# A change to a kernel

A Trainium2 kernel in raw Bass. Each change is traced through the code before it is run; then its result is given, and at the end why.

## The inputs

The reference program's inputs, by name, type and shape:

~~~text
x: float32 [8, 512, 256]
cond_256: float32 [8, 64]
cond_64: float32 [8, 64]
mask_SxS_bk1: bool [512, 512]
L0_cond_Wq: float32 [256, 256]
L0_cond_Wk: float32 [256, 256]
L0_cond_Wv: float32 [256, 256]
L0_cond_Wo: float32 [256, 256]
L0_cond_rms_scale: float32 [256]
L0_cond_Wc: float32 [512, 64]
L0_cond_bc: float32 [512]
L1_cond_rms_w: float32 [256]
L1_cond_wg_W: float32 [256, 8]
L1_cond_wg_b: float32 [8]
L1_cond_gg_W: float32 [64, 8]
L1_cond_gg_b: float32 [8]
L1_cond_W1: float32 [8, 256, 512]
L1_cond_b1: float32 [8, 512]
L1_cond_W2: float32 [8, 512, 512]
L1_cond_b2: float32 [8, 512]
L1_cond_W3: float32 [8, 512, 256]
L1_cond_b3: float32 [8, 256]
L2_cond_input_basis: float32 [64, 256]
L2_cond_mode_to_rank: float32 [64, 64]
L2_cond_output_basis: float32 [64, 256]
L3_cond_q_right: float32 [4, 64]
L3_cond_spectral_gate: float32 [1, 1, 1, 64]
~~~

## The kernel

This version passes the check below. Parts that the changes do not touch are left out, as marked.

~~~python
import numpy as np
from contextlib import ExitStack
import concourse.bass as bass
import concourse.mybir as mybir
F32 = mybir.dt.float32
F32R = mybir.dt.float32r
BF16 = mybir.dt.bfloat16
U8 = mybir.dt.uint8
I32 = mybir.dt.int32
U32 = mybir.dt.uint32
ALU = mybir.AluOpType
ACT = mybir.ActivationFunctionType
AX = mybir.AxisListType
P = 128
B, S, E = 8, 512, 256
H = 16
D = E // H
C = 64
NX = 8
M = 512
KT = E // P
ST = S // P
NT = B * ST
GH = 4
NG = H // GH
GROUPS = B * NG
PARTS = 3
FIRST_SENDS = ((0, 2, 4), (1, 3), (5,)), ((1,), (), (4,))
FIRST_KEY_SENDS = ((0, 0),), ((5, 0), (2, 1), (3, 1))
PAIRS = [(0, 0), (1, 0), (0, 1), (1, 1), (0, 2), (2, 0)]
KQ = len(PAIRS) * D
STACK_STEPS = 3
MASKED = -7.0 * 2.0 ** 125
SHIFTS = 2
FLOOR = -1.0e38
TW = 256
TT = TW // P
TOPK = 2
NTILES = B * S * TOPK // TW + NX - 1
REGION = B * S + TW
NULL_ROW = NX * REGION
LOST_ROW = NULL_ROW + TW
RW = E + 2
KB = 64
BETA = 3
HT = M // P
CW = 512
NS, NL, NY, ROWS_FIRST = 7, 4, 3, 5
QD = E // 4
W_COLS = ((0, KT * M), (KT * M, (KT + HT) * M), ((KT + HT) * M, (KT + HT) * M + HT * E))
W_ALL = W_COLS[2][1]
B_ALL = 2 * HT + E
CHUNKS = NX * W_ALL // CW
CHUNK_BUFFERS = 3
WARM = 12
MATRIX_PAUSE = 0
KNOWN = B - 2
EARLY = (KNOWN * S * TOPK - NX * (TW - 1)) // TW
LATE = NTILES - EARLY
assert EARLY % 2 == 0
HALVES = EARLY // 2, (LATE + 1) // 2
TABLE_PARTS = 5
class Signal:
    def __init__(self, sem, events, step=1):
        self.sem, self.value, n = sem, {}, 0
        for event in events:
            n += step
            self.value[event] = n
    def at(self, event):
        return self.sem, self.value[event]
class Count:
    def __init__(self, sem, stages):
        self.sem, self.value, self.n, total = sem, {}, 0, 0
        for stage, steps in stages:
            total += steps
            self.value[stage] = total
    def at(self, stage, before=0):
        return self.sem, self.value[stage] - before
class Queue:
    def __init__(self, engine):
        self.engine, self.seen = engine, {}
    def wait_ge(self, sem, value):
        if value > self.seen.get(sem.name, 0):
            self.seen[sem.name] = value
            self.engine.wait_ge(sem, value)
def chain(b, out):
# ... lines 87 to 89 left out
    for st in range(ST):
# ... lines 91 to 93 left out
    for _ in range({KNOWN - 1: 11, KNOWN: 16, B - 1: 6}.get(b, 8)):
        yield
    for st in range(ST):
# ... lines 97 to 99 left out
    for _ in range({KNOWN - 1: 3, B - 1: 10}.get(b, 5)):
# ... lines 101 to 105 left out
    for st in range(ST):
# ... lines 107 to 109 left out
    for _ in range(4):
# ... lines 111 to 114 left out
    for _ in range(7 if b == B - 1 else 2):
        yield
    for step in ("gate_max", "gate_exp", "gate_norm"):
        out.append((step, b))
        for _ in range(1 if step == "gate_exp" else apart):
# ... lines 120 to 122 left out
        for _ in range(apart):
# ... lines 124 to 131 left out
    for _ in range(4 if b == KNOWN - 1 else 6):
# ... lines 133 to 140 left out
    for _ in range(2):
        yield
        out.extend(tables[:1])
        del tables[:1]
    for k in range(TOPK):
# ... lines 146 to 152 left out
        for st in range(ST):
            out.append(("scatter", b, k, st))
            if st % 2:
                yield
                out.extend(tables[:1])
                del tables[:1]
def matrices(out):
# ... lines 160 to 198 left out
def attention_order(out):
    def project_steps(b):
        return [("project", b, qk, half) for qk in range(2) for half in range(2)]
    def value_steps(b):
        steps = [("project_v", b, st) for st in range(ST)]
        for n in reversed(range(STACK_STEPS if b else 0)):
            steps.insert(n + 1, ("stack", b, n))
        return steps
    def finish_steps(b):
        return [("project_o", b, st) for st in range(ST)] + [("chain", b)]
    chains, todo, rests, parted = [], [], [], []
    def work_off():
        step = todo.pop(0)
        if step[0] == "chain":
            chains.append(chain(step[1], out))
        else:
            out.append(step)
            if step[0] == "project":
                rests.append(("rest",) + step[1:])
        if todo and todo[0][0] == "stack":
            work_off()
    for half in range(2):
        for qk in range(2):
            step = ("project", 0, qk, half)
            if (qk, half) == (1, 0):
                out.append(("masks", 0))
            out.extend((step, ("rest",) + step[1:]))
            if qk:
                out.append(("send_key", half, 0))
            out.append(("part",) + step[1:])
        out.append(("send_key", half, 1))
        for qk, part in ((0, 0), (0, 1), (1, 0), (0, 2), (1, 2)):
            out.append(("send", qk, half, part))
    out.extend((("masks", 1), ("constants",)))
    for i in range(GROUPS + 3):
        b = i // NG
        if i % NG == 0 and b + 1 < B:
            todo[:0] = project_steps(b + 1) if b else sum(zip(project_steps(1), value_steps(0)), ())
        if i % NG == 2 and b + 1 < B:
            todo += value_steps(b + 1)
        if i == 2:
            todo += [("prepare",), ("modulation",)]
        for k in range(ST):
            if i % NG == 2 and k == 2 and 0 <= b - 1 < B - 1:
                todo += finish_steps(b - 1)
            g, kt = (i - 2, k - 2) if k > 1 else (i - 3, ST - 2 + k)
            for n in range(GH):
                if i < GROUPS:
                    out.append(("row", i, n, k))
                if k == 0 and n == 0 and 0 <= i - 1 < GROUPS:
                    out.append(("split_maxima", i - 1))
                if 0 <= i - 2 < GROUPS:
                    out.append(("col", i - 2, k, n))
                    if k % 2 == 0 and n == 2:
                        out.append(("clear", i - 2, k, 0))
                if (i, k, n) == (GROUPS + 2, 0, 2):
                    for m in range(HT):
                        out.append(("layer1", 0, m))
                if n == 2 and k % 2 == 0 and 0 <= g < GROUPS:
                    out.append(("weigh", g, kt))
                    out.append(("weigh", g, kt + 1))
                if n == 0 and rests:
                    step = rests.pop(0)
                    out.append(step)
                    parted.append(("part",) + step[1:])
                if n == 2 and parted:
                    out.append(parted.pop(0))
                if 0 <= i - 3 < GROUPS:
                    if (k, n) == (1, 1):
                        out.append(("normalise", i - 3))
                    elif (k, n) == (1, 3):
                        out.append(("divide", i - 3))
                    elif (k, n) == (2, 0) and i % 2 == 0:
                        out.append(("turn_back", i - 3))
                if (i < GROUPS or i < GROUPS + 2 and n % 2) and chains and next(chains[0], chains) is chains:
                    chains.pop(0)
            if k == 1 and 0 <= i - 1 < GROUPS:
                out.append(("maxima_rows", i - 1))
            n, step = divmod((i - 1) * ST + k, 2)
            for name, c in ((("store_chunk", n - 2), ("split_chunk", n - 1), ("fetch_chunk", n)), ())[step]:
                if 0 <= c < CHUNKS:
                    out.append((name, c))
            if k == 3 and i == GROUPS - NG // 2:
                out.append(("first_weights",))
            if (i, k) == (GROUPS, 1):
                out.append(("near",))
                for j in range(2):
                    out.extend((("fetch_rows", j), ("fetch_biases", j)))
                out.append(("fetch_rows", 2))
                for layer in range(3):
                    out.append(("fetch_weights", layer, 0))
            if (i, k) == (GROUPS + 1, 2):
                out.append(("turn", 0))
            if (i, k) == (GROUPS + 1, 3):
                out.append(("stacks",))
                for layer in range(3):
                    out.append(("fetch_weights", layer, 1))
            for _ in range(2 if i < 2 or len(todo) > 12 else 1):
                if todo:
                    work_off()
    out.extend(todo)
    return chains
def expert_order(out, side, later):
    def fetch(layer, j):
        if j < NTILES:
            out.append(("fetch_weights", layer, j))
    def fetch_rows(j):
        if j < NTILES:
            out.extend((("fetch_rows", j), ("fetch_biases", j)))
    def add_output(j, tt):
        if j >= 0:
            out.append(("add", j, tt))
    def small_step(matrix):
        if next(later, out) is out and matrix:
            next(side, out)
    out.extend((("experts", "transfers"), ("fetch_biases", 2)))
    for j in range(3, ROWS_FIRST):
        fetch_rows(j)
    out.append(("quaternions",))
    fetch(0, 2)
    for j in range(NTILES):
        for m in range(HT):
            out.append(("layer2", j, m))
            small_step(m % 2 == 0)
            if (j, m) == (0, 1):
                out.extend((("experts", "engines"), ("turn", 1)))
        fetch(1, j + 2)
        add_output(j - 1, TT - 1)
# ... lines 327 to 341 left out
    add_output(NTILES - 1, TT - 1)
    assert next(side, out) is out and next(later, out) is out
    for pair in range(1, B // 2 + 1):
        for step in ("ranked", "mixed"):
            if pair < B // 2:
                out.append((step, pair))
        if pair > 1:
            out.extend((("combined", 2 * pair - 2), ("combined", 2 * pair - 1)))
def final_order(out):
    for b in range(NL):
# ... lines 352 to 354 left out
    for b in range(B):
        for k in range(KT if b + 1 < B else 0):
            out.append(("turn_x2", b + 1, k))
        for st in range(ST):
# ... lines 359 to 361 left out
        out.append(("store", b))
def stages(order, name):
    return [tuple(at) for step, *at in order if step == name]
def build(nc, d, out):
    with ExitStack() as ctx:
        _build(nc, ctx, d, out)
def _build(nc, ctx, d, out):
    V, A, G, T = nc.vector, nc.scalar, nc.gpsimd, nc.tensor
# ... lines 370 to 372 left out
    class Writer:
        def __init__(self):
            self.order = first
        def append(self, step):
            self.order.append(step)
        def extend(self, steps):
            self.order.extend(steps)
    writer = Writer()
    def piece_by_piece():
        for _ in range(MATRIX_PAUSE):
            yield
        for _ in pieces:
            writer.extend(side)
            side.clear()
            yield
        writer.extend(side)
        side.clear()
    def later(chains):
        for rest in chains:
            yield from rest
        for st in range(ST):
            writer.append(("project_o", B - 1, st))
            yield
        yield from chain(B - 1, writer)
    chains = attention_order(writer)
    writer.order = second
    expert_order(writer, piece_by_piece(), later(chains))
    final_order(third)
    order = first + second + third
    phase = ExitStack()
    def sb(name, shape, dt=F32):
        return phase.enter_context(nc.sbuf_tensor(name, shape, dt))
    def lasting(name, shape, dt=F32):
        return ctx.enter_context(nc.sbuf_tensor(name, shape, dt))
    bank = [ctx.enter_context(nc.psum_tensor(f"bank{i}", [P, 512], F32)) for i in range(8)]
# ... lines 408 to 416 left out
    with nc.sbuf_tensor("stacks0", [P, 2, H, S], BF16) as stacks0:
        pass
    w0 = lasting("w0", [P, W_ALL // CW, 2, CW], F32R)
    with ExitStack() as before:
        x2T = [before.enter_context(nc.sbuf_tensor(f"x2T{i}", [P, KT, S], F32)) for i in range(2)]
        fin = [before.enter_context(nc.sbuf_tensor(f"fin{i}", [P, ST, E], F32)) for i in range(2)]
        x2b = [before.enter_context(nc.sbuf_tensor(f"x2b{i}", [P, ST, E], F32)) for i in range(NL)]
# ... lines 424 to 458 left out
    wv = sb("wv", [P, KT, E])
    xT = [sb(f"xT{i}", [P, KT, S]) for i in range(2)]
# ... lines 461 to 466 left out
    vaug = [sb(f"vaug{i}", [P, ST, H, D + 1]) for i in range(2)]
# ... lines 468 to 482 left out
    def tile_buffers(i):
        return ([sb(f"rowsT{i}_{n}", [P, KT, TW], F32R) for n in range(2)], [sb(f"hid1_{i}_{n}", [P, HT, TW], F32R) for n in range(2)],
                [sb(f"hid2_{i}_{n}", [P, HT, TW], F32R) for n in range(2)])
# ... lines 486 to 488 left out
    w = [w0, sb("w1", [P, W_ALL // CW, 2, CW], F32R)]
    rowsT, hid1, hid2 = zip(first_tile_buffers, tile_buffers(1))
    yout = [sb(f"yout{i}", [P, TT, E]) for i in range(NY)]
    biases += [biases1] + [sb(f"biases{i}", [P, B_ALL]) for i in range(2, NS)]
# ... lines 493 to 502 left out
    ab_hi, ab_lo = ([a[:, 2 * KT * S + n * KT * E:2 * KT * S + (n + 1) * KT * E] for a in w_flat] for n in range(2))
    x_dram, xT_dram = d["x"], d["xT"]
    split_dram = nc.dram_tensor("split_parts", (B, 2, PARTS, H // 8 * P, S), BF16, kind="Internal").ap()
    modulation_dram = nc.dram_tensor("modulations", (B, 2 * E), F32, kind="Internal").ap()
    x2_dram = nc.dram_tensor("x2", (B * S + TW, E), F32, kind="Internal").ap()
    split_weights = nc.dram_tensor("split_weights", (NX, P, W_ALL // CW, 2, CW), U32, kind="Internal").ap()
    routed = nc.dram_tensor("routed", (LOST_ROW + P, RW), F32, kind="Internal").ap()
    def sem(name):
        return ctx.enter_context(nc.semaphore(name))
    def signal(name, events, step=1):
        return Signal(sem(name), events, step)
    def of(name):
        return stages(order, name)
    projects, rows_at, cols_at = of("project"), of("row"), of("col")
    b_st = [(b, st) for b in range(B) for st in range(ST)]
    projected = signal("projected", projects)
    v_projected = signal("v_projected", of("project_v"))
    modulated = signal("modulated", of("modulation"))
    row_scored = signal("row_scored", rows_at)
    col_scored = signal("col_scored", cols_at)
    weighed = signal("weighed", of("weigh"))
    max_turned = signal("max_turned", of("maxima_rows"))
# ... lines 525 to 527 left out
    counted = signal("counted", of("place"))
    side_pe = Signal(sem("side_products"), [s for s in order if s[0] in ("gram", "eliminate", "mixed", "combined")])
    rows_turned = signal("rows_turned", of("turn"))
    multiplied = [signal(f"multiplied{n}", of(f"layer{n}")) for n in (1, 2, 3)]
# ... lines 532 to 534 left out
    middle = signal("middle", projects)
    v_ready = signal("v_ready", of("project_v"))
    shifts = signal("shifts", of("modulation"))
    max_rows = signal("max_rows", of("maxima_rows"))
    exped = signal("exped", cols_at)
    o_ready = signal("o_ready", of("project_o"))
    x1T_ready = signal("x1T_ready", of("turn_x1"))
# ... lines 542 to 546 left out
    rows_high = signal("rows_high", of("turn"))
    rectified = signal("rectified", [(n, *at) for s, *at in order for n in (1, 2) if s == f"layer{n}"])
    y_scaled = signal("y_scaled", of("layer3"))
    x2T_whole = signal("x2T_whole", of("turn_x2"))
    x2T_high = signal("x2T_high", of("turn_x2"))
    ab_high = signal("ab_high", [(b,) for b in range(B)])
    rests = signal("rests", of("rest"))
    gains = signal("gains", of("modulation"))
    max_found = signal("max_found", rows_at)
    cleared = signal("cleared", of("clear"))
    normal = Count(sem("normal"), [(at, 3 + at[0] % 2) for at in of("normalise")])
    squares = Signal(sem("squares"), [s for s in order if s[0] in ("square_o", "square_x1")])
    scaled = signal("scaled", of("scale"))
    PICKS = {"gate_max": 1, "gate_norm": 2, "pick": 2, "picked": 2, "index": 1}
    gate_dve = Count(sem("gate_dve"), [(s, PICKS[s[0]]) for s in order if s[0] in PICKS])
    masks_made = sem("masks_made")
    prepared = sem("prepared")
    TABLE = 4, 7, 3, 4, 6
    tables = Count(sem("tables"), [(s, TABLE[s[2]] + ((0, 0, 0, 0, 5), (1, 1, 0, 0, 0))[s[1]][s[2]]) for s in order if s[0] == "table"])
    MATRIX = {"gram": 2, "eliminate": 3, "norm": 3, "unit": 1,
              "gate_quat": 1, "right": 4, "left": 2, "spread": 4, "basis_copy": 1, "basis_quat": 5, "basis_done": 1,
              "ranked": 1, "combined": 1}
    ROOT = (1,) + (4,) * BETA
    ORTHOGONAL = (2,) + ROOT[1:] + (3, 3)
    def matrix_steps(s):
        if s[0] in ("orthogonalise", "root"):
            return ORTHOGONAL[s[1]] if s[0] == "orthogonalise" else ROOT[s[2]]
        return MATRIX[s[0]] - (s[0] == "left" and s[2] == 0)
    matrix = Count(sem("matrix"), [(s, matrix_steps(s)) for s in order if s[0] in (*MATRIX, "orthogonalise", "root")])
    rows_split = signal("rows_split", of("turn"))
    hidden_low = signal("hidden_low", [(n, *at) for s, *at in order for n in (1, 2) if s == f"layer{n}"])
    y_biased = signal("y_biased", of("layer3"))
    x2T_low = signal("x2T_low", of("turn_x2"))
# ... lines 580 to 586 left out
    CHOICE = {"logits": 2, "gate_max": 1, "gate_norm": 1, "pick": 3, "picked": 2, "count": 1, "ranks": 7, "slot": 1, "index": 3,
              "weight": 1}
    gate_pool = Count(sem("gate_pool"), [(s, CHOICE[s[0]] - 2 * (s[0] in ("pick", "picked") and s[2] > 0) + 2 * (s == ("ranks", B - 1))) for s in order if s[0] in CHOICE and s[0::2] != ("weight", 0)])
    w_high = signal("w_high", of("split_chunk"))
    w_low = signal("w_low", of("split_chunk"))
    ROOTED = {"shift_rows": ST, "residual": 2 + 4 * BETA, "normalised": ST, "root_x1": 2 + 4 * BETA}
    rooted = Count(sem("rooted"), [(s, ROOTED[s[0]]) for s in order if s[0] in ROOTED])
    dma_w = [sem(f"dma_weights{i}") for i in range(2)]
    dma_wv, dma_masks = sem("dma_value_weights"), [sem(f"dma_masks{i}") for i in range(2)]
# ... lines 596 to 600 left out
    dma_first = [sem(f"dma_first{i}") for i in range(2)]
    dma_mrow = [sem(f"dma_mrow{i}") for i in range(2)]
    dma_modulations = sem("dma_modulations")
    dma_gain = [sem(f"dma_gain{i}") for i in range(2)]
    dma_x1 = sem("dma_residual")
    dma_scatter = [sem(f"dma_scatter{i}") for i in range(TOPK)]
    dma_ends = sem("dma_ends")
    dma_chunk = [sem(f"dma_chunk{i}") for i in range(CHUNK_BUFFERS)]
    dma_split = [sem(f"dma_split{i}") for i in range(CHUNK_BUFFERS)]
    dma_layer = [[sem(f"dma_layer{n}_{i}") for i in range(2)] for n in range(3)]
    dma_biases = [sem(f"dma_biases{i}") for i in range(NS)]
    dma_rows = [sem(f"dma_rows{i}") for i in range(NS)]
    dma_add = sem("dma_add")
    dma_quat = sem("dma_quat")
    dma_x2 = [sem(f"dma_x2_{i}") for i in range(NL)]
    dma_out = [sem(f"dma_out{i}") for i in range(2)]
    CONSTANTS = 23
    MASKS = 4
    CHANGED = 2 * NTILES
    N_ENDS = NX
    N_SMALL, N_COND, N_WO, N_QUAT = 9, 4, 2 * GH, 7
    PREPARED = 1 + KT + 3
    misc_stages = ("project", "project_v", "modulation", "maxima_rows", "project_o", "turn_x1", "gate", "place", "gram",
                   "eliminate", "turn", "mixed", "combined", "turn_x2")
    misc_users = [s for s in order if s[0] in misc_stages]
    misc_place = {s: n for n, s in enumerate(misc_users)}
    col_place = {at: n for n, at in enumerate(cols_at)}
    row_place = {at: n for n, at in enumerate(rows_at)}
    project_place = {at: n for n, at in enumerate(projects)}
    hidden_users = [s for s in order if s[0] in ("layer1", "layer2", "last")]
    hidden_place = {s: n for n, s in enumerate(hidden_users)}
    outs_place = {at: n for n, at in enumerate(of("layer3"))}
    def evicted(step):
        name, *at = step
        at = tuple(at)
        if name in ("gram", "eliminate", "combined"):
            return matrix.at(step, 1 if name == "gram" else 0)
        return {"project": rests, "project_v": v_ready, "modulation": gains, "maxima_rows": max_rows, "project_o": o_ready,
                "turn_x1": x1T_ready, "gate": logits_ready, "place": ranks_ready, "mixed": mixed_ready, "turn": rows_split,
                "turn_x2": x2T_whole, "last": summed}[name].at(at)
    def misc_bank(step):
        n = misc_place[step]
        return bank[6 + n % 2], n >= 2 and evicted(misc_users[n - 2])
    def hidden_bank(step):
        n = hidden_place[step]
        if n < 4:
            return bank[n], False
        name, *at = hidden_users[n - 4]
        freed = summed.at(tuple(at)) if name == "last" else rectified.at((int(name[-1]), *at))
        return bank[n % 4], freed
    LAST_GROUP = GROUPS - 1
    def chunk_stored(c):
        return dma_split[c % CHUNK_BUFFERS], 16 * (c // CHUNK_BUFFERS + 1)
    def layer_loaded(layer, j):
        return dma_layer[layer][j % 2], 16 * (j // 2 + 1 + (j % 2 == 0))
    def biases_loaded(j):
        return dma_biases[j % NS], 16 * (j // NS + 1)
    def weights_of(j, layer, a, b):
        chunk, first = divmod(W_COLS[layer][0] + a, CW)
        return [w[j % 2][:, chunk, n, first:first + b - a] for n in range(2)]
    def last_product(layer, j):
        return multiplied[layer].at((j, (HT, HT, TT)[layer] - 1))
    def stacks_loaded(queue, b, half):
        if b == 0:
            queue.wait_ge(dma_first[half], 2 * 16 * len(PAIRS))
        else:
            for qk in range(2):
                queue.wait_ge(dma_stack[qk], 16 * len(PAIRS) * b)
    def first_rows(qk, half, part, r):
        assert PAIRS[r][qk] == part
        return ((qst, kst)[qk][0][r:KQ:len(PAIRS), half * (H // 2):(half + 1) * (H // 2), :], parts[qk][:, half, part, :])
    def last_col(b):
        return col_scored.at((b * NG + NG - 1, ST - 1, GH - 1))
    def weighed_all(gi):
        return weighed.at((gi, ST - 1))
# ... lines 676 to 678 left out
    def wide(a):
        return a.unsqueeze(2).to_broadcast([P, ST, NX])
    oh, eq = (gt[:, 4], gt[:, 5]), gt[:, 3]
    def serial(queue, count):
        def step(op, *args, **kw):
            if count.n:
                queue.wait_ge(count.sem, count.n)
            op(*args, **kw).then_inc(count.sem, 1)
            count.n += 1
        return step
    def first_guess(step, O, y, v):
        step(O.tensor_scalar, y.bitcast(I32), v.bitcast(I32), -0.5, float(0x5f3759df), ALU.mult, ALU.add)
    def better_guess(step, O, y, v, tmp):
        step(O.tensor_tensor, tmp, y, y, ALU.mult)
        step(O.tensor_tensor, tmp, tmp, v, ALU.mult)
        step(O.tensor_scalar, tmp, tmp, -0.5, 1.5, ALU.mult, ALU.add)
        step(O.tensor_tensor, y, y, tmp, ALU.mult)
    def inverse_rms(step, O, sums):
        step(O.tensor_scalar, sums[:, 1], sums[:, 0], 1.0 / E, 1e-6, ALU.mult, ALU.add)
        first_guess(step, O, sums[:, 3], sums[:, 1])
        for _ in range(BETA):
            better_guess(step, O, sums[:, 3], sums[:, 1], sums[:, 2])
    def projections_over(queue):
        queue.wait_ge(*v_projected.at((B - 1, ST - 1)))
        queue.wait_ge(*lows.at(projects[-1]))
        for qk in range(2):
            queue.wait_ge(dma_parts[qk], 32 * (B - 1))
    def stacks_over(queue):
        queue.wait_ge(*last_col(B - 1))
        queue.wait_ge(*max_found.at((LAST_GROUP, GH - 1, ST - 1)))
        queue.wait_ge(*max_turned.at((LAST_GROUP,)))
        queue.wait_ge(*cleared.at((LAST_GROUP, 2, 0)))
    def attention_over(queue):
        queue.wait_ge(*max_found.at((LAST_GROUP, GH - 1, ST - 1)))
        queue.wait_ge(*weighed_all(LAST_GROUP))
        queue.wait_ge(*normal.at((LAST_GROUP,)))
        for c in range(CHUNKS - CHUNK_BUFFERS, CHUNKS):
            queue.wait_ge(*chunk_stored(c))
    def sync_program(engine):
        sp = Queue(engine)
        start = nc.sync.dma_start
        def load_x(b):
            if b >= 2:
                sp.wait_ge(*v_projected.at((b - 2, ST - 1)))
            start(xT[b % 2][:, :, :], xT_dram[:, b * S:(b + 1) * S].rearrange("(k p) s -> p k s", p=P)).then_inc(dma_x[b % 2], 16)
        def load_gain(b):
            if b >= 2:
                sp.wait_ge(*rooted.at(("normalised", b - 2)))
            sp.wait_ge(dma_modulations, 16)
            start(gain_shift[b % 2][:, :], modulation_dram[b:b + 1].to_broadcast([P, 2 * E])).then_inc(dma_gain[b % 2], 16)
        def load_xin(b):
            if b >= 2:
                sp.wait_ge(*rooted.at(("normalised", b - 2)))
            start(xin[b % 2][:, :, :], x_dram[b * S:(b + 1) * S, :].rearrange("(j p) e -> p j e", p=P)).then_inc(dma_xin[b % 2], 16)
# ... lines 733 to 736 left out
        load_x(1)
        start(wv[:, :, :], d["WvT"].rearrange("(k p) e -> p k e", p=P)).then_inc(dma_wv, 16)
        start(mask8[:, 1], d["maskT"].rearrange("(j p) t -> p j t", p=P)).then_inc(dma_masks[1], 16)
        for step in order:
            name, *at = step
            if name == "send":
                qk, half, part = at
                sp.wait_ge(*(high, middle, lows)[part].at((0, qk, half)))
                for r in FIRST_SENDS[qk][part]:
                    start(*first_rows(qk, half, part, r)).then_inc(dma_first[half], 16)
            elif name == "part" and at[0]:
                b, qk, half = at
                sp.wait_ge(*lows.at((b, qk, half)))
                start(split_dram[b, qk][:, half * P:(half + 1) * P, :].rearrange("n p s -> p n s"),
                      parts[qk][:, half]).then_inc(dma_parts[qk], 16)
            elif name == "stack":
                b, n = at
                for qk in range(2):
                    sp.wait_ge(dma_parts[qk], 32 * b)
                    if b >= 2:
                        sp.wait_ge(*last_col(b - 2))
                    for r in range(n, len(PAIRS), STACK_STEPS):
                        start((qst, kst)[qk][b % 2][r:KQ:len(PAIRS), :, :].rearrange("d (a h) s -> d a (h s)", a=2),
                              split_dram[b, qk, PAIRS[r][qk]].rearrange("(a d h) s -> d a (h s)", a=2, d=D)).then_inc(dma_stack[qk], 16)
            elif name == "project_v":
                b, st = at
                if st == ST - 1 and b + 2 < B:
                    load_x(b + 2)
            elif name == "constants":
                start(condw[:, 0], d["condT"]).then_inc(dma_cond, 16)
                start(wc[0:C], d["WcT"]).then_inc(dma_cond, 16)
# ... lines 768 to 818 left out
            elif name == "project_o":
                b, st = at
                if b == 0 and st < 2:
                    load_gain(st)
            elif name == "shift_rows":
# ... lines 824 to 892 left out
    def tensor_program(engine):
        pe = Queue(engine)
        def take(bank_and_signal):
            ps, freed = bank_and_signal
            if freed:
                pe.wait_ge(*freed)
            return ps
        def products(ps, weights, factors):
            for k, (w, x) in enumerate(zip(weights, factors)):
                for n, (p, q) in enumerate(((0, 0), (0, 1), (1, 0))):
                    product = T.matmul(ps, w[p], x[q], start=(k == 0 and n == 0), stop=(k == len(weights) - 1 and n == 2))
            return product
        def side_stage(step):
            name, *at = step
            if name == "gram":
                ps = take(misc_bank(step))
                pe.wait_ge(dma_small, 16 * N_SMALL)
                T.matmul(ps[0:KB, 0:KB], raw[:, 0], raw[:, 0], start=True, stop=True).then_inc(side_pe.sem, 1)
            elif name == "eliminate":
                j, = at
                ps = take(misc_bank(step))
                pe.wait_ge(ident_made, 2)
                pe.wait_ge(*matrix.at(("eliminate", j - 1) if j else ("gram",)))
# ... lines 916 to 918 left out
            elif name == "mixed":
                pair, = at
                ps = take(misc_bank(step))
                pe.wait_ge(*matrix.at(("ranked", pair)))
                T.matmul(ps[:, 0:E], mtrT[:, :], rcob[pair % 2][:, 0], start=True, stop=True).then_inc(side_pe.sem, 1)
            elif name == "combined":
                b, = at
                ps = take(misc_bank(step))
                pe.wait_ge(*mixed_ready.at((b // 2,)))
                pe.wait_ge(padded, 2)
                pe.wait_ge(dma_quat, 16 * N_QUAT)
                for k in range(KT):
                    product = T.matmul(ps[:, k * E:(k + 1) * E], basis[:, b % 2, k * P:(k + 1) * P], rcob[b // 2 % 2][:, 1],
                                       start=True, stop=True)
                product.then_inc(side_pe.sem, 1)
        pe.wait_ge(ident_made, 2)
        for _ in range(WARM):
            T.matmul(bank[0][:, 0:P], ident[:, :], ident[:, :], start=True, stop=True)
        for step in order:
            name, *at = step
            if name == "project":
                b, qk, half = at
                ps = take(misc_bank(step))
                pe.wait_ge(dma_w[qk], 16)
                pe.wait_ge(dma_x[b % 2], 16 * (b // 2 + 1))
                for k in range(KT):
                    product = T.matmul(ps[:, :], wqk[:, qk, k, half * P:(half + 1) * P], xT[b % 2][:, k, :],
                                       start=(k == 0), stop=(k == KT - 1))
                product.then_inc(projected.sem, 1)
            elif name == "project_v":
                b, st = at
                ps = take(misc_bank(step))
                pe.wait_ge(dma_wv, 16)
                for k in range(KT):
                    product = T.matmul(ps[:, 0:E], xT[b % 2][:, k, st * P:(st + 1) * P], wv[:, k, :],
                                       start=(k == 0), stop=(k == KT - 1))
                product.then_inc(v_projected.sem, 1)
            elif name == "modulation":
                ps = take(misc_bank(step))
                pe.wait_ge(prepared, PREPARED)
                pe.wait_ge(dma_cond, 16 * N_COND)
                pe.wait_ge(constants_made, CONSTANTS)
                T.matmul(ps[0:B, :], condS[:, :], wc, start=True, stop=True).then_inc(modulated.sem, 1)
            elif name == "row":
                gi, hh, st = at
                b, h = gi // NG, gi % NG * GH + hh
                n = row_place[gi, hh, st]
                if n >= 3:
                    pe.wait_ge(*max_found.at(rows_at[n - 3]))
                stacks_loaded(pe, b, h // (H // 2))
                T.matmul(bank[n % 3][:, :], qst[b % 2][0:KQ, h, st * P:(st + 1) * P], kst[b % 2][0:KQ, h, :],
                         start=True, stop=True).then_inc(row_scored.sem, 1)
            elif name == "col":
                gi, kt, hh = at
                b, h = gi // NG, gi % NG * GH + hh
                n = col_place[gi, kt, hh]
                ps = bank[3 + n % 2]
                if n >= 2:
                    pe.wait_ge(*exped.at(cols_at[n - 2]))
                pe.wait_ge(dma_mrow[gi % 2], 16 * (gi // 2 + 1))
                pe.wait_ge(constants_made, CONSTANTS)
                limit = (gi, kt, hh) in cleared.value
                product = T.matmul(ps[:, :], kst[b % 2][0:KQ + SHIFTS, h, kt * P:(kt + 1) * P], qst[b % 2][0:KQ + SHIFTS, h, :],
                                   start=True, stop=limit)
                if not limit:
                    pe.wait_ge(masks_made, MASKS)
                    product = T.matmul(ps[:, :], identb[:, :], mneg[:, 1, kt, :], start=False, stop=True)
                product.then_inc(col_scored.sem, 1)
            elif name == "weigh":
                gi, kt = at
                b = gi // NG
                if kt == 0 and gi:
                    pe.wait_ge(*normal.at((gi - 1,), 2 + (gi - 1) % 2))
                pe.wait_ge(masks_made, MASKS)
                pe.wait_ge(*v_ready.at((b, ST - 1)))
                pe.wait_ge(constants_made, CONSTANTS)
                pe.wait_ge(*exped.at((gi, kt - kt % 2 + 1, GH - 1)))
                if kt % 2 == 0:
                    pe.wait_ge(*cleared.at((gi, kt, 0)))
                for hh in range(GH):
                    h = gi % NG * GH + hh
                    product = T.matmul(bank[5][32 * hh:32 * hh + D + 1, :], vaug[b % 2][:, kt, h, :],
                                       pt[col_place[gi, kt, hh] % len(pt)][:, :], start=(kt == 0), stop=(kt == ST - 1))
                product.then_inc(weighed.sem, 1)
            elif name == "maxima_rows":
                gi, = at
                ps = take(misc_bank(step))
                pe.wait_ge(*max_split.at((gi,)))
                pe.wait_ge(masks_made, MASKS)
                pe.wait_ge(constants_made, CONSTANTS)
                for st in range(ST):
                    product = T.matmul(ps[:, st * P:(st + 1) * P], m2[gi % 2][:, st], identb[:, :], start=True, stop=True)
                product.then_inc(max_turned.sem, 1)
            elif name == "project_o":
                b, st = at
                ps = take(misc_bank(step))
                pe.wait_ge(dma_wo, 16 * N_WO)
                for g in range(NG // 2):
                    pe.wait_ge(*normal.at((b * NG + 2 * g + 1,)))
                    product = T.matmul(ps[:, 0:E], oT[b % 2][:, g, st * P:(st + 1) * P], wo[:, g, :], start=(g == 0),
                                       stop=(g == NG // 2 - 1))
                product.then_inc(o_projected.sem, 1)
            elif name == "turn_x1":
                b, k = at
                ps = take(misc_bank(step))
                pe.wait_ge(*rooted.at(("normalised", b)))
                pe.wait_ge(ident_made, 2)
                for st in range(ST):
                    product = T.transpose(ps[:, st * P:(st + 1) * P], xw[:, st, k * P:(k + 1) * P], ident[:, :])
                product.then_inc(x1_turned.sem, 1)
            elif name == "gate":
                b, = at
                ps = take(misc_bank(step))
                pe.wait_ge(*x1T_ready.at((b, KT - 1)))
                pe.wait_ge(prepared, PREPARED)
# ... lines 1034 to 1041 left out
            elif name == "place":
                b, = at
                ps = take(misc_bank(step))
                pe.wait_ge(*gate_pool.at(("count", b)))
                pe.wait_ge(constants_made, CONSTANTS)
# ... lines 1047 to 1051 left out
            elif name == "turn":
                j, = at
                ps = take(misc_bank(step))
                pe.wait_ge(dma_rows[j % NS], 16 * (j // NS + 1))
                for k in range(KT):
                    for tt in range(TT):
                        product = T.transpose(ps[:, k * TW + tt * P:k * TW + (tt + 1) * P],
                                              rows[j % NS][:, tt, k * P:(k + 1) * P], ident[:, :])
                product.then_inc(rows_turned.sem, 1)
            elif name == "layer1":
                j, m = at
                ps = take(hidden_bank(step))
                if j == 0:
                    pe.wait_ge(*max_found.at(rows_at[-1]))
                    pe.wait_ge(*exped.at(cols_at[-1]))
                pe.wait_ge(*layer_loaded(0, j))
                pe.wait_ge(*rows_split.at((j,)))
                products(ps[:, 0:TW], [weights_of(j, 0, k * M + m * P, k * M + (m + 1) * P) for k in range(KT)],
                         [[x[:, k, :] for x in rowsT[j % 2]] for k in range(KT)]).then_inc(multiplied[0].sem, 1)
            elif name == "layer2":
                j, m = at
                ps = take(hidden_bank(step))
                pe.wait_ge(*layer_loaded(1, j))
                pe.wait_ge(*hidden_low.at((1, j, HT - 1)))
                products(ps[:, 0:TW], [weights_of(j, 1, k * M + m * P, k * M + (m + 1) * P) for k in range(HT)],
                         [[x[:, k, :] for x in hid1[j % 2]] for k in range(HT)]).then_inc(multiplied[1].sem, 1)
            elif name == "layer3":
                j, tt = at
                n = outs_place[j, tt]
                ps = bank[4 + n % 2]
                if n >= 2:
                    pe.wait_ge(*y_biased.at((j - 1, tt)))
# ... lines 1084 to 1087 left out
            elif name == "turn_x2":
                b, k = at
                ps = take(misc_bank(step))
                pe.wait_ge(dma_x2[b % NL], 16 * (b // NL + 1))
                for st in range(ST):
                    product = T.transpose(ps[:, st * P:(st + 1) * P], x2b[b % NL][:, st, k * P:(k + 1) * P], ident[:, :])
                product.then_inc(x2_turned.sem, 1)
            elif name == "last":
                b, st = at
                ps = take(hidden_bank(step))
                pe.wait_ge(*x2T_low.at((b, KT - 1)))
                pe.wait_ge(*ab_low.at((b,)))
# ... lines 1100 to 1104 left out
    def scalar_program(engine):
        act = Queue(engine)
        def square(sums, src, n):
            if n >= 2:
                act.wait_ge(squares.sem, n - 1)
            A.activation(squared[n % 2][:, :], src, ACT.Square, accum_out=sums).then_inc(squares.sem, 1)
        for step in order:
            name, *at = step
            if name == "project":
                b, qk, half = at
                ps, _ = misc_bank(step)
                act.wait_ge(*projected.at((b, qk, half)))
                if b == 1:
                    for sent in dma_first:
                        act.wait_ge(sent, 2 * 16 * len(PAIRS))
                elif b:
                    act.wait_ge(dma_parts[qk], 32 * (b - 1))
                A.activation(parts[qk][:, half, 0, :], ps[:, :], ACT.Copy).then_inc(high.sem, 1)
            elif name == "send_key":
                half, n = at
                for r, part in FIRST_KEY_SENDS[n]:
                    act.wait_ge(*(high, middle)[part].at((0, 1, half)))
                    nc.scalar.dma_start(*first_rows(1, half, part, r)).then_inc(dma_first[half], 16)
            elif name == "part":
                b, qk, half = at
                n = project_place[b, qk, half]
                act.wait_ge(*rests.at((b, qk, half)))
                A.activation(parts[qk][:, half, 1, :], rest[n % 2][:, :], ACT.Copy).then_inc(middle.sem, 1)
            elif name == "project_v":
                b, st = at
                ps, _ = misc_bank(step)
                act.wait_ge(*v_projected.at((b, st)))
                if b >= 2:
                    act.wait_ge(*weighed_all((b - 2) * NG + NG - 1))
                A.activation(vaug[b % 2][:, st, :, 0:D], ps[:, 0:E].rearrange("p (h d) -> p h d", d=D),
                             ACT.Copy).then_inc(v_ready.sem, 1)
            elif name == "prepare":
                act.wait_ge(dma_cond, 16 * N_COND)
                A.activation(condw[:, 1], condw[:, 0], ACT.Exp, scale=-1.0).then_inc(cond_exped.sem, 1)
            elif name == "modulation":
                ps, _ = misc_bank(step)
                act.wait_ge(*modulated.at(()))
                A.activation(modulations[:, E:2 * E], ps[0:B, 0:E], ACT.Copy).then_inc(shifts.sem, 1)
            elif name == "maxima_rows":
                gi, = at
                ps, _ = misc_bank(step)
                act.wait_ge(*max_turned.at((gi,)))
                if gi >= 2:
                    act.wait_ge(dma_mrow[gi % 2], 16 * (gi // 2))
                A.activation(mrow[gi % 2][:, :], ps[0:GH * SHIFTS, :], ACT.Copy).then_inc(max_rows.sem, 1)
            elif name == "col":
                gi, kt, hh = at
                n = col_place[gi, kt, hh]
                act.wait_ge(*col_scored.at((gi, kt, hh)))
                if n >= len(pt):
                    act.wait_ge(*weighed.at(cols_at[n - len(pt)][:2]))
                A.activation(pt[n % len(pt)][:, :], bank[3 + n % 2][:, :], ACT.Exp, scale=float(D) ** -0.5).then_inc(exped.sem, 1)
            elif name == "project_o":
                b, st = at
# ... lines 1164 to 1218 left out
            elif name in ("layer1", "layer2"):
# ... lines 1220 to 1229 left out
                place = rectified.value[n, j, m] - 1
                if place >= len(full):
                    act.wait_ge(hidden_low.sem, place - len(full) + 1)
                A.activation(full[place % len(full)][:, :], ps[:, 0:TW], ACT.Relu,
                             bias=biases[j % NS][:, column:column + 1]).then_inc(rectified.sem, 1)
            elif name == "layer3":
# ... lines 1236 to 1261 left out
    def vector_program(engine):
# ... lines 1263 to 1266 left out
        def gate_step(op, *args, **kw):
            op(*args, **kw).then_inc(gate_dve.sem, 1)
            gate_n[0] += 1
        def side_stage(step):
# ... lines 1271 to 1327 left out
            elif name == "right":
                i, = at
                R = (((0, 1), (1, 1), (2, 1), (3, 1)), ((1, -1), (0, 1), (3, -1), (2, 1)),
# ... lines 1331 to 1334 left out
            elif name == "left":
                i, k = at
                L = (((0, 1), (1, -1), (2, -1), (3, -1)), ((1, 1), (0, 1), (3, -1), (2, 1)),
# ... lines 1338 to 1370 left out
        def over_tiles(a, n):
            return a.unsqueeze(1).to_broadcast([P, n, NX])
        def over_experts(a, n):
            return a.unsqueeze(2).to_broadcast([P, n, NX])
        for step in order:
            name, *at = step
            if name == "rest":
# ... lines 1378 to 1382 left out
                if n >= 2:
                    dve.wait_ge(*lows.at(projects[n - 2]))
                V.tensor_tensor(rest[n % 2][:, :], ps[:, :], parts[qk][:, half, 0, :], ALU.subtract).then_inc(rests.sem, 1)
            elif step == ("masks", 0):
                dve.wait_ge(dma_masks[0], 16)
                V.tensor_scalar(mneg[:, 0], mask8[:, 0], MASKED, None, ALU.mult).then_inc(masks_made, 1)
            elif step == ("masks", 1):
                dve.wait_ge(ident_made, 2)
                V.tensor_copy(identb[:, :], ident[:, :]).then_inc(masks_made, 1)
                V.memset(bank[5][:, :], 0.0).then_inc(masks_made, 1)
                dve.wait_ge(dma_masks[1], 16)
                V.tensor_scalar(mneg[:, 1], mask8[:, 1], MASKED, None, ALU.mult).then_inc(masks_made, 1)
# ... lines 1395 to 1432 left out
            elif name == "clear":
                gi, kt, hh = at
                pr = pt[col_place[gi, kt, hh] % len(pt)]
                dve.wait_ge(*exped.at((gi, kt, hh)))
                dve.wait_ge(masks_made, MASKS)
                V.scalar_tensor_tensor(pr[:, :], mneg[:, 1, kt, :], -MASKED, pr[:, :], ALU.add, ALU.min).then_inc(cleared.sem, 1)
            elif name == "normalise":
# ... lines 1440 to 1444 left out
                if n:
                    dve.wait_ge(normal.sem, n)
                V.transpose(tn[:, :, :].rearrange("p a c -> p (a c)"), bank[5][:, :]).then_inc(normal.sem, 1)
            elif name == "divide":
                gi, = at
# ... lines 1450 to 1599 left out
        def constant(op, *args, **kw):
            if made[0]:
                pool.wait_ge(constants_made, made[0])
            op(*args, **kw).then_inc(constants_made, 1)
            made[0] += 1
# ... lines 1605 to 1612 left out
        for step in order:
# ... lines 1614 to 1768 left out
def kernel(**inputs):
# ... lines 1770 to 1775 left out
    def columns(b):
        return b.reshape(NX, M // P, P).transpose(0, 2, 1)
    def pairs(c):
        return c.reshape(B // 2, 2 * C).T
    def by_halves(m):
        return m.reshape(E, 2, H // 2, D).transpose(0, 1, 3, 2).reshape(E, E)
    def rows_of(m):
        return m.reshape(NX, m.shape[1] // P, P, m.shape[2]).transpose(0, 2, 1, 3).reshape(NX, P, -1)
# ... lines 1784 to 1798 left out
    d = {n[3:]: nc.dram_tensor(n, v.shape, mybir.dt.from_np(v.dtype), kind="ExternalInput").ap()
         for n, v in arrays.items()}
    out = nc.dram_tensor("out", (B * S, E), F32, kind="ExternalOutput").ap()
# ... lines 1802 to 1805 left out
~~~

## The check

Each version is built for the chip and then run in the instruction-level simulator with its race detector on. The run must end, and the outputs must be finite and agree with the reference within bounds. A version can fail by a data race, a semaphore race, a deadlock, NaN or inf, wrong values, a read of memory that it has not written, or a refusal by the build. The simulator fills memory that was never written with NaN and refuses most reads of bytes that still belong to an earlier tile. The race detector takes semaphore waits and drains, with what follows from them, as order. Queue order serves between TensorE's matmuls and transposes, except in the row-tile case below; on another engine it does not order a compute instruction's write after an earlier compute instruction's read, whatever the distance. It also counts as data races, when nothing orders them, two engines on one PSUM bank and 32-partition quadrant, reads included; two matmuls from different row tiles of one tiling mode into one bank and quadrant; and two Pool instructions in which different Q7 cores both read or both write the same 16 partitions, the cores being counted from each operand's start partition. A wait on an engine's compute instruction covers its earlier compute instructions. Most reads of SBUF or PSUM bytes last written under another tensor's name are refused, padding included.

## Change 1, to the kernel above

~~~diff
--- before.py
+++ after.py
@@ -220,8 +220,8 @@
     for half in range(2):
         for qk in range(2):
             step = ("project", 0, qk, half)
-            if (qk, half) == (1, 0):
-                out.append(("masks", 0))
+            if (qk, half) in ((1, 0), (0, 1)):
+                out.append(("masks", half))
             out.extend((step, ("rest",) + step[1:]))
             if qk:
                 out.append(("send_key", half, 0))
@@ -229,11 +229,12 @@
         out.append(("send_key", half, 1))
         for qk, part in ((0, 0), (0, 1), (1, 0), (0, 2), (1, 2)):
             out.append(("send", qk, half, part))
-    out.extend((("masks", 1), ("constants",)))
+    out.append(("constants",))
+    out.extend(value_steps(0))
     for i in range(GROUPS + 3):
         b = i // NG
         if i % NG == 0 and b + 1 < B:
-            todo[:0] = project_steps(b + 1) if b else sum(zip(project_steps(1), value_steps(0)), ())
+            todo[:0] = project_steps(b + 1)
         if i % NG == 2 and b + 1 < B:
             todo += value_steps(b + 1)
         if i == 2:
@@ -257,7 +258,9 @@
                 if n == 2 and k % 2 == 0 and 0 <= g < GROUPS:
                     out.append(("weigh", g, kt))
                     out.append(("weigh", g, kt + 1))
-                if n == 0 and rests:
+                if i < 2 and (k % 2, n) == (1, 1) and todo:
+                    work_off()
+                if n == (3 if i < 2 else 0) and rests:
                     step = rests.pop(0)
                     out.append(step)
                     parted.append(("part",) + step[1:])
@@ -293,8 +296,8 @@
                 out.append(("stacks",))
                 for layer in range(3):
                     out.append(("fetch_weights", layer, 1))
-            for _ in range(2 if i < 2 or len(todo) > 12 else 1):
-                if todo:
+            for _ in range(2 if len(todo) > 12 else 1):
+                if todo and i >= 2:
                     work_off()
     out.extend(todo)
     return chains
@@ -622,7 +625,7 @@
     PREPARED = 1 + KT + 3
     misc_stages = ("project", "project_v", "modulation", "maxima_rows", "project_o", "turn_x1", "gate", "place", "gram",
                    "eliminate", "turn", "mixed", "combined", "turn_x2")
-    misc_users = [s for s in order if s[0] in misc_stages]
+    misc_users = [s for s in order if s[0] in misc_stages and s[:2] != ("project_v", 0)]
     misc_place = {s: n for n, s in enumerate(misc_users)}
     col_place = {at: n for n, at in enumerate(cols_at)}
     row_place = {at: n for n, at in enumerate(rows_at)}
@@ -641,6 +644,11 @@
     def misc_bank(step):
         n = misc_place[step]
         return bank[6 + n % 2], n >= 2 and evicted(misc_users[n - 2])
+    def value_bank(b, st):
+        if b == 0:
+            return bank[3 + st // 2][:, st % 2 * E:(st % 2 + 1) * E], False
+        ps, freed = misc_bank(("project_v", b, st))
+        return ps[:, 0:E], freed
     def hidden_bank(step):
         n = hidden_place[step]
         if n < 4:
@@ -947,10 +955,11 @@
                 product.then_inc(projected.sem, 1)
             elif name == "project_v":
                 b, st = at
-                ps = take(misc_bank(step))
+                ps = take(value_bank(b, st))
                 pe.wait_ge(dma_wv, 16)
+                pe.wait_ge(dma_x[b % 2], 16 * (b // 2 + 1))
                 for k in range(KT):
-                    product = T.matmul(ps[:, 0:E], xT[b % 2][:, k, st * P:(st + 1) * P], wv[:, k, :],
+                    product = T.matmul(ps, xT[b % 2][:, k, st * P:(st + 1) * P], wv[:, k, :],
                                        start=(k == 0), stop=(k == KT - 1))
                 product.then_inc(v_projected.sem, 1)
             elif name == "modulation":
@@ -973,8 +982,7 @@
                 b, h = gi // NG, gi % NG * GH + hh
                 n = col_place[gi, kt, hh]
                 ps = bank[3 + n % 2]
-                if n >= 2:
-                    pe.wait_ge(*exped.at(cols_at[n - 2]))
+                pe.wait_ge(*(exped.at(cols_at[n - 2]) if n >= 2 else v_ready.at((0, ST - 1))))
                 pe.wait_ge(dma_mrow[gi % 2], 16 * (gi // 2 + 1))
                 pe.wait_ge(constants_made, CONSTANTS)
                 limit = (gi, kt, hh) in cleared.value
@@ -1132,11 +1140,11 @@
                 A.activation(parts[qk][:, half, 1, :], rest[n % 2][:, :], ACT.Copy).then_inc(middle.sem, 1)
             elif name == "project_v":
                 b, st = at
-                ps, _ = misc_bank(step)
+                ps, _ = value_bank(b, st)
                 act.wait_ge(*v_projected.at((b, st)))
                 if b >= 2:
                     act.wait_ge(*weighed_all((b - 2) * NG + NG - 1))
-                A.activation(vaug[b % 2][:, st, :, 0:D], ps[:, 0:E].rearrange("p (h d) -> p h d", d=D),
+                A.activation(vaug[b % 2][:, st, :, 0:D], ps.rearrange("p (h d) -> p h d", d=D),
                              ACT.Copy).then_inc(v_ready.sem, 1)
             elif name == "prepare":
                 act.wait_ge(dma_cond, 16 * N_COND)
~~~

### Trace

1. The diff, hunk by hunk.
- Hunk 1: `("masks", 1)` moves from after the first block to just before `("project", 0, 0, 1)`. It touches the VectorE queue, `masks_made`, `identb`, `bank[5]`, `mneg[:, 1]` and `dma_masks[1]`.
- Hunk 2: `value_steps(0)` is emitted directly after `("constants",)`, and `todo` at i = 0 holds only `project_steps(1)`.
- Hunk 3: for i < 2, `work_off()` runs at odd k, n = 1, and `rests` is popped at n = 3.
- Hunk 4: the end-of-k `work_off()` runs only for i >= 2.
- Hunk 5: `misc_users` drops `("project_v", 0, st)`, which renumbers `misc_place` for banks 6 and 7.
- Hunk 6: new `value_bank`. For b = 0 it gives half of `bank[3]` or `bank[4]` with `freed` False.
- Hunk 7: TensorE `project_v` uses `value_bank` and adds a `dma_x` wait.
- Hunk 8: TensorE `col` for n < 2 waits on `v_ready.at((0, ST - 1))`.
- Hunk 9: ScalarE `project_v` reads from `value_bank`.

2. `value_bank` for b = 0, with ST = 4 and E = 256.
- st 0 gives `bank[3][:, 0:256]`, and st 1 gives `bank[3][:, 256:512]`.
- st 2 gives `bank[4][:, 0:256]`, and st 3 gives `bank[4][:, 256:512]`.
- 256 fp32 values are 1 KiB, so each slice lies inside its 2 KiB bank and spans all 128 partitions, four quadrants.
- The shape is [128, 256], the same as `ps[:, 0:E]` before. The `rearrange("p (h d) -> p h d", d=D)` gives [128, 16, 16], which matches `vaug[...][:, st, :, 0:D]`. PSUM is a legal matmul output and a legal ScalarE input.

3. Order of the value steps. For b = 0, `range(STACK_STEPS if b else 0)` is empty, so `value_steps(0)` is four `project_v` steps in a row, (0,0) to (0,3). `Signal` numbers them 1 to 4 on both `v_projected` and `v_ready`.

4. TensorE waits for these four steps. `take` skips its wait because `freed` is False. What remains is `pe.wait_ge(dma_wv, 16)` and `pe.wait_ge(dma_x[0], 16)`; the latter was already seen at `("project", 0, 0, 0)`, so `Queue` drops it. TensorE therefore issues eight matmuls, KT = 2 per step, with no wait on ScalarE among them. The last matmul of each step increments `v_projected` to 1, 2, 3, 4.

5. ScalarE for the same steps. At st 0, `act.wait_ge(*v_projected.at((b, st)))` waits for value 1, the `b >= 2` wait is skipped, and the activation reads `bank[3][:, 0:256]` on all quadrants. Question: what separates that read from the st 1 matmuls writing `bank[3][:, 256:512]`?
- The read is ordered after the st 0 matmuls only, through value 1.
- The st 1 matmuls wait on nothing that ScalarE increments. The first TensorE wait on `v_ready` is the new one in `col`, emitted at i = 2, long after.
- No earlier ScalarE wait covers them either. Before this point ScalarE has waited on `projected`, `high`, `middle` and `rests` for batch 0. All of these concern TensorE work issued before the value matmuls.
- The Trainium skill, page "PSUM — Partial Sum Buffer", states that two engines on one bank and quadrant collide even at disjoint columns. The check counts such a pair as a data race, reads included.

The pair is unordered by construction, whatever the timing. The same holds on `bank[4]`: the read at st 2 waits for value 3, while the st 3 matmuls write the other half. Finding: a PSUM bank conflict on banks 3 and 4.

6. Comparison with the earlier version. There, each `project_v` step took `misc_bank`, alternating banks 6 and 7, and waited on `evicted(misc_users[n - 2])`, the last reader of that bank. For batch 0 this wait is gone, and two consecutive steps now share a bank, which is the gap of step 5.

7. Accumulation bits. Steps 0 and 1 share `bank[3]`. `start=(k == 0)` at st 1 clears the written-bits of the whole bank, but the st 0 group has both its matmuls earlier in TensorE order, and only bits are cleared. The data of st 0 stays, so the values are unharmed.

8. Is the race preceded by a deadlock or a refusal? The masks move comes first in the order.
- `("masks", 0)` still precedes `("project", 0, 1, 0)` at half 0, and `("masks", 1)` now precedes `("project", 0, 0, 1)`. The increments stay 1 + 3 = 4 = MASKS.
- `("masks", 1)` waits on `ident_made` 2 and `dma_masks[1]` 16. The `mask8[:, 1]` load is started in the sync prologue, before the `for step in order` loop, after `load_x(1)`, which has no wait for b = 1, and after the `wv` load. It depends on no VectorE result.
- The producer of `ident_made` is in lines left out; TensorE already waits for 2 before its warm-up.
- The memset of `bank[5]` meets no printed TensorE user until `weigh`, which waits on `masks_made` 4.

No cycle shows here.

9. The schedule for i < 2, run by hand.
- i = 0, k = 1, n = 1: `project(1,0,0)`; its `rest` comes at n = 3 and its `part` at k = 2, n = 2.
- i = 0, k = 3: `project(1,0,1)`, with `rest` at n = 3 and `part` at i = 1, k = 0, n = 2.
- i = 1, k = 1 and k = 3: `project(1,1,0)` and `project(1,1,1)`; the last `part` falls at i = 2, k = 0, n = 2.
- i = 2: `todo` receives `value_steps(1)`, which is pv0, stack0, pv1, stack1, pv2, stack2, pv3, then `prepare` and `modulation`. The first `work_off` is at the end of k = 0, after the last `part`, so `sp.wait_ge(dma_parts[qk], 32)` follows both stores of each qk in the sync queue.

10. Banks 6 and 7 after renumbering. The users are four batch-0 projections (0 to 3), then `project(1,0,0)` 4, `project(1,0,1)` 5, `project(1,1,0)` 6 at i = 1, k = 1, `maxima_rows(0)` 7 at the end of that k, and `project(1,1,1)` 8.
- User 4 waits on `rests` of user 2, and user 6 on `rests` of user 4, emitted at i = 0.
- User 7 waits on the `rest` of user 5, and user 8 on the `rest` of user 6, emitted at i = 1, k = 1, n = 3.

Every awaited step is emitted before its waiter. No printed line calls `misc_bank` for `("project_v", 0, st)`, so the missing keys are not looked up in the printed code.

11. `col` at n = 0 and 1 writes `bank[3]` and `bank[4]` after `v_ready` reaches 4. A wait on the last ScalarE copy covers the three earlier ones, so this reuse is ordered.

12. `load_x(2)` now comes at `("project_v", 0, 3)` and waits for `v_projected` 4, which follows all batch-0 reads of `xT[0]` on TensorE. The sync queue blocks there only on matmuls needing `dma_wv` and `dma_x[0]`, both issued earlier. `dma_x[0]` reaches 32 only after those waits at 16 were met. For later batches the added wait repeats a value that `project` has already waited for.

13. The deciding lines of step 5 are all printed. Parts of `chain`, `expert_order`, `final_order`, `matrices`, `side_stage`, `kernel` and the Pool program are left out and are not assumed.

14. Weighing. Steps 7 to 12 show no refusal, deadlock or wrong count. The fault of step 5 is present on every schedule and arises before the attention loop starts: the ScalarE read of `bank[3][:, 0:256]` against the TensorE write of `bank[3][:, 256:512]`, then the same on `bank[4]`. The forecast is a data race, reported as a PSUM bank conflict.

Verdict before the run: it fails with a data race (chance of passing: 4 in 100).

### Result

The version failed with a data race.

~~~text
PsumBankConflict: PSUM bank conflict (core 0): Activation READ(bank3) and the earlier PE WRITE(bank3) both use PSUM bank 3, partitions 0-31, and nothing orders them: the earlier instruction is PE instruction #24 and engine Activation is only synchronized with PE instructions through #22.
Prior Instruction I-15599 :  PE Matmult out=[dt.float32@bank3_set+256:[[512, 128], [1, 256]]] in=[dt.float32@wv_set+256:[[512, 128], [1, 256]], dt.float32@xT0_set+640:[[1024, 128], [1, 128]]] start_tensor_calc=False stop_tensor_calc=True tile_size=(128, 128) tile_position=(0, 0)  update:S[v_projected]++1
Current Instruction I-5623 : ACT Activation wait:S[v_projected]>=1 out=[dt.float32@vaug0_set:[[1088, 128], [17, 16], [1, 16]]] in=[dt.float32@bank3_set:[[512, 128], [1, 256]], 0, 1, 0] func=ActivationFunctionType.Copy  update:S[v_ready]++1
~~~

## Trying a fix

Step 5 found it: PE instruction #24, writing `bank3_set+256` for st 1, is unordered with the Activation on `bank3_set`, synchronised through #22 by `v_projected>=1`. ScalarE must wait for both writers of the shared bank, on banks 3 and 4 alike.

~~~diff
--- before.py
+++ after.py
@@ -1142,5 +1142,5 @@
                 b, st = at
                 ps, _ = value_bank(b, st)
-                act.wait_ge(*v_projected.at((b, st)))
+                act.wait_ge(*v_projected.at((b, st if b else st - st % 2 + 1)))
                 if b >= 2:
                     act.wait_ge(*weighed_all((b - 2) * NG + NG - 1))
~~~

For batch 0 the ScalarE waits become 2, 2, 4, 4, so each read follows both writes of its bank. TensorE issues all four products without a wait on ScalarE, so no cycle arises, and `col` still waits for `v_ready` 4 before reuse. Later batches and all counts stay as they were. The remaining risk is a second fault in the moved masks or schedule, on left-out lines; the traced order makes that unlikely. Chance of passing: 88 in 100.

The patched version passed the check.

The run confirms the ScalarE wait as a cure for `bank[3]` and shows no second fault; the patched version was not run on a chip. The same line covers `bank[4]`, which the message had not reported. The order added is one of two that sharing a bank allows, so the "must" above is too strict: the second product into a bank could instead wait for the `v_ready` of the first copy, as before the change. Given up is any overlap of a batch-0 copy with the later value products of its own bank. The masks move, schedule and renumbering pass together, and no run tested one alone.

## Why change 1 failed

The deciding rule is the checker's, and the Trainium skill, page "PSUM — Partial Sum Buffer", states it for the chip: two engines on one bank and quadrant collide even at disjoint columns. A chip would be harmed when the two overlap: `PSUM_COLLISION` and wrong reads (not run). Before the change, the batch-0 value steps all used `bank[7]`, and from st 1 on each waited, through `evicted(misc_users[n - 2])`, for the `v_ready` of the step before.

The trace in hindsight. Step 6 is wrong in one detail: in the passing kernel the four batch-0 value steps did not alternate banks. They were interleaved with `project_steps(1)`, took `misc_place` 5, 7, 9 and 11, and so shared one bank. Step 5 decided it, with both of its pairs. Step 8 left the producer of `ident_made` to left-out lines, and step 10 could check the dropped `misc_place` keys only in printed code. The patched version keeps the masks move, the schedule and the renumbering, and its pass settles both doubts for the simulator.

To carry over. When a change packs two matmul outputs into one PSUM bank, check that each ScalarE or VectorE read of either part is ordered against every matmul into that bank and quadrant, not only against those of its own columns: either the read waits for the matmul, or the matmul waits for the read.
